# A change to a kernel

A Trainium2 kernel in raw Bass. Each change is traced through the code before it is run; then its result is given, and at the end why.

## The inputs

From the reference program:

~~~python
kernel_name = 'mk_perceiver_d1_seqx_r4_1ae3d5'
~~~

The reference program's inputs, by name, type and shape:

~~~text
x: float32 [2, 64, 256]
ctx_1024: float32 [2, 1024, 256]
L0_xattn_Wq: float32 [256, 1024]
L0_xattn_Wkv: float32 [256, 2048]
L0_xattn_null_key: float32 [64]
L0_xattn_null_value: float32 [64]
L0_xattn_Wout: float32 [1024, 256]
L0_xattn_bout: float32 [256]
L0_attn_Wq: float32 [256, 256]
L0_attn_Wk: float32 [256, 256]
L0_attn_Wv: float32 [256, 512]
L0_attn_Wg: float32 [256, 512]
L0_attn_Wgk1: float32 [256, 16]
L0_attn_Wgk2: float32 [16, 256]
L0_attn_bgk2: float32 [256]
L0_attn_Wo: float32 [512, 256]
L0_attn_g_norm_weight: float32 [128]
L0_ffn_wg: float32 [256, 8]
L0_ffn_fc1_w: float32 [8, 1024, 256]
L0_ffn_fc1_b: float32 [8, 1024]
L0_ffn_fc2_w: float32 [8, 1024, 256]
L0_ffn_fc2_b: float32 [8, 256]
L0_ffn_ln_gamma: float32 [256]
L0_ffn_ln_beta: float32 [256]
~~~

## The kernel

This version passes the check below. Parts that the changes do not touch are left out, as marked.

~~~python
from contextlib import ExitStack
import numpy as np
import concourse.bass as bass
from concourse import mybir
F32 = mybir.dt.float32
F32R = mybir.dt.float32r
BF16 = mybir.dt.bfloat16
F16 = mybir.dt.float16
U32 = mybir.dt.uint32
ALU = mybir.AluOpType
ACT = mybir.ActivationFunctionType
AX = mybir.AxisListType
P = 128
B, S, D = 2, 64, 256
NK = 1024
H, DH = 16, 64
INNER = H * DH
DC = D // P
CK = 256
NC = NK // CK
KT = CK // P
G = 2
HG = H // G
PG = HG // 2
NPAIR = H // 2
PK = PG // KT
LH, LDK, LDV, LR = 4, 64, 128, 16
UNIT = 1024.0
SCORE_SCALE = DH ** -0.5 / UNIT ** 2
LEVELS = [32, 16, 8, 4, 2, 1]
NL = len(LEVELS)
GATE_NORM = 16.0
E, FH = 8, 1024
FC = FH // P
N_TOK = B * S
CAP = 2 * int(1.25 * ((N_TOK + E - 1) // E))
SLOTS = 64
LN_EPS = 1e-5
GATE_EPS = 1.1920929e-07
assert B * S == P and CAP <= SLOTS
C_EYE, C_ONES, C_STRICT, C_IOTA8, C_FIRST, C_MASK, C_DECAY, C_SLOT = 0, 128, 256, 384, 392, 400, 784, 1552
C_WIDTH = C_SLOT + E * SLOTS
# ... lines 43 to 50 left out
    for n, half in enumerate(LEVELS):
        block, right = t // (2 * half), t // half % 2 == 1
# ... lines 53 to 56 left out
        u, at = t[:, None], t[None, :]
# ... lines 58 to 62 left out
def block_kernel(nc, a, out):
    with ExitStack() as whole:
        def sem(name):
            return whole.enter_context(nc.semaphore(name))
        def alloc(stack, name, shape, dt=F32):
            return stack.enter_context(nc.sbuf_tensor(name, shape, dt))
        ps = whole.enter_context(nc.psum_tensor("ps", [P, 8, 512], F32))
        def keep(name, shape, dt=F32):
            return alloc(whole, name, shape, dt)
        const = keep("const", [P, C_WIDTH])
        eye = const[:, C_EYE:C_EYE + P]
# ... lines 74 to 86 left out
        xnT = keep("xnT", [P, DC, P])
# ... lines 88 to 92 left out
        w_lq = keep("w_lq", [P, DC, LH * LDK])
        w_lk = keep("w_lk", [P, DC, LH * LDK])
        w_lv = keep("w_lv", [P, DC, LH * LDV])
        w_lg = keep("w_lg", [P, DC, LH * LDV])
# ... lines 97 to 113 left out
        NE = 4
# ... lines 115 to 138 left out
        lin = ExitStack()
        lqT = alloc(lin, "lqT", [P, 2, 2, P])
        lkT = alloc(lin, "lkT", [P, 2, P])
        lowT = alloc(lin, "lowT", [32, P])
        gate = alloc(lin, "gate", [P, 4, LH * LDK])
        lv = alloc(lin, "lv", [P, LH * LDV])
        silu = alloc(lin, "silu", [P, 2, LH * LDV])
        decay = alloc(lin, "decay", [P, 2, NL, P])
        kx = alloc(lin, "kx", [P, 2, NL, P])
        qx = alloc(lin, "qx", [P, 2, NL, 2, 64])
        att = alloc(lin, "att", [P, LH, P])
        lo = alloc(lin, "lo", [P, 3, LH * LDV])
        loT = decay[:, 0, 0:LH]
        lstat = alloc(lin, "lstat", [P, 4, LH])
        lin.close()
        moe = whole
        top = alloc(moe, "top", [P, E])
        top_idx = alloc(moe, "top_idx", [P, E], U32)
        below = alloc(moe, "below", [P, E])
# ... lines 158 to 240 left out
        qk_psum = sem("qk_psum")
        qk_ready = sem("qk_ready")
        v_psum = sem("v_psum")
        v_ready = sem("v_ready")
        g_psum = sem("g_psum")
        gln_ready = sem("gln_ready")
        g_ready = sem("g_ready")
        dec_psum = sem("dec_psum")
        dec_ready = sem("dec_ready")
        gtanh_ready = sem("gtanh_ready")
        kx_ready = sem("kx_ready")
        kx_pool = sem("kx_pool")
        gain_ready = sem("gain_ready")
        own_psum = sem("own_psum")
        qx_ready = sem("qx_ready")
        lev_psum = sem("lev_psum")
        att_ready = sem("att_ready")
# ... lines 258 to 290 left out
        NU = len(units)
        STEPS = NU * KT
        AHEAD = KT + 1
        def mix_bank(half, g):
            return 2 * half + g
        K_BANK, S_BANK = 4, 6
        NULL_BANK = (3, 0)
        Y_BANK = (2, 5)
        def den_bank(g):
            return (4, 6)[g]
        def value_bank(g):
            return (5, 7)[g]
        def w_k_piece(w, i):
            return w[:, i // KT, :, (i % KT) * PK * P:(i % KT + 1) * PK * P]
        block = whole.enter_context(nc.Block())
        @block.sync
        def _(sp):
            def load_ctxT(n):
                if n >= 2:
                    if n == 2:
                        sp.wait_ge(first_ready, 1)
                    else:
                        sp.wait_ge(ctxT_ready, n - 2)
                cols = slice(n * CK, (n + 1) * CK)
                sp.dma_start(stage_t[:, n % 2], a["ctxT"][:, cols].rearrange("(c p) n -> p c n", p=P)).then_inc(ld_ctxT[n], 16)
            def load_ctx(n):
                if n >= 2:
                    sp.wait_ge(ctx_ready, n - 1)
                rows = slice(n * CK, (n + 1) * CK)
                sp.dma_start(stage_n[:, n % 2], a["ctx"][rows].rearrange("(t p) d -> p t d", p=P)).then_inc(ld_ctx[n], 16)
            def load_wk(i):
                sp.dma_start(w_k_piece(w_k_stage, i),
                             a["Wkv"][:, i * PK * P:(i + 1) * PK * P].rearrange("(c p) n -> p c n", p=P)).then_inc(ld_wk[i], 16)
            def chunked(name, p=P):
                return a[name].rearrange("(c p) n -> p c n", p=p)
            def in_each_row(name):
                return a[name].rearrange("(o d) -> o d", o=1).broadcast_to([P, a[name].shape[0]])
# ... lines 328 to 348 left out
            def spread_queries(g):
                sp.wait_ge(q_low, g + 1)
                for r in range(2):
                    for half in range(2):
                        sp.dma_start(q_two[64 * half:64 * half + 64, g, r],
                                     q_split[64 * r:64 * r + 64, g]).then_inc(ld_q[g], 16)
# ... lines 355 to 366 left out
            sp.dma_start(w_lv[:], chunked("lWv")).then_inc(ld_lin, 16)
            sp.dma_start(w_lg[:], chunked("lWg")).then_inc(ld_lin, 16)
            sp.dma_start(w_lo[:], chunked("lWo")).then_inc(ld_lin, 16)
            sp.dma_start(w_gk1[:], chunked("Wgk1")).then_inc(ld_lin, 16)
# ... lines 371 to 392 left out
        def _(pool):
            nc.gpsimd.memset(warmer[:], 0.5).then_inc(warmer_ready, 1)
            nc.gpsimd.memset(minus_half[:], -0.5).then_inc(half_ready, 1)
            pool.wait_ge(half_ready, 1)
            def low_part(dst, full, high):
                return nc.gpsimd.tensor_tensor(dst, full, high.bitcast(F32), ALU.subtract)
            def low_wk(i):
                pool.wait_ge(wk_high, i + 1)
                low_part(w_k_piece(w_k_l, i), w_k_piece(w_k_stage, i), w_k_piece(w_k_h, i)).then_inc(wk_ready[i], 1)
            def low_ctxT(n):
                pool.wait_ge(ctxT_high, n)
                low_part(ctxT_l[:, n % 2], stage_t[:, n % 2], ctxT_h[:, n % 2]).then_inc(ctxT_ready, 1)
            def low_ctx(n):
                pool.wait_ge(ctx_high, n + 1)
                low_part(ctx_l[:, n % 2], stage_n[:, n % 2], ctx_h[:, n % 2]).then_inc(ctx_ready, 1)
            for n in range(3):
                pool.wait_ge(var_ready, n + 1)
                nc.gpsimd.tensor_tensor(stat[:, n, 9:10], stat[:, n, 8:9], minus_half[:, 0:1], ALU.pow).then_inc(rstd_ready, 1)
                if n == 0:
                    nc.gpsimd.memset(ex_sum[:], 0.0).then_inc(zero_ready, 1)
                    low_wk(2)
                    low_wk(3)
                    low_ctxT(1)
                    pool.wait_ge(zero_ready, 1)
                    pool.wait_ge(ctxT_ready, 1)
                    pool.wait_ge(null_ready, 2)
                    for r in range(2):
                        row = slice(64 * r, 64 * r + 1)
                        heads = ex_sum[row].rearrange("p (j r) b q -> p r j (b q)", r=2)[:, r]
                        nc.gpsimd.tensor_copy(heads, null_ex[row]).then_inc(null_sums, 1)
                    pool.wait_ge(null_sums, 2)
                    low_ctx(0)
                    for n in range(1, B * NC):
                        low_ctx(n)
                        if n + 1 < B * NC:
                            low_ctxT(n + 1)
                    pool.wait_ge(ld_null_v, 16)
                    nc.gpsimd.tensor_scalar(null_ex[:], null_ex[:], null_v[:], None, ALU.mult).then_inc(null_values, 1)
                    pool.wait_ge(ld_const, 16)
                    nc.gpsimd.tensor_copy(strict_b[:], strict).then_inc(triangle_ready, 1)
                    nc.gpsimd.tensor_copy(ones_b[:], ones).then_inc(triangle_ready, 1)
                    pool.wait_ge(wo_psum, 1)
                    nc.gpsimd.memset(lowT[:], 1.0).then_inc(zero_ready, 1)
                    nc.gpsimd.memset(lqT[:], 0.0).then_inc(zero_ready, 1)
                if n == 1:
                    pool.wait_ge(qk_ready, 3)
                    for pair, first, last in ((1, 0, 4), (0, 4, NL), (1, 4, NL)):
                        pool.wait_ge(dec_ready, 2 if first == 0 else 3)
                        nc.gpsimd.tensor_tensor(kx[:, pair, first:last], decay[:, pair, first:last],
                                                lkT[:, pair].unsqueeze(1).broadcast_to([P, last - first, P]),
                                                ALU.mult).then_inc(kx_pool, 1)
                    pool.wait_ge(ms_ready, 1)
                    nc.gpsimd.tensor_tensor(lstat[:, 2], lstat[:, 1], minus_half[:], ALU.pow).then_inc(lr_ready, 1)
                if n == 2:
                    nc.gpsimd.memset(hT[:], 0.0).then_inc(zero_ready, 1)
            pool.wait_ge(var_ready, 4)
            nc.gpsimd.tensor_tensor(stat[:, 3, 9:10], stat[:, 3, 8:9], minus_half[:, 0:1], ALU.pow).then_inc(rstd_ready, 1)
        @block.scalar
        def _(act):
            seq = [0]
            def link(ins):
                seq[0] += 1
                ins.then_inc(act_seq, 1)
                act.wait_ge(act_seq, seq[0])
            def copy(dst, src, done):
                nc.scalar.activation(dst, src, ACT.Copy).then_inc(done, 1)
            def split_wk(i):
                act.wait_ge(ld_wk[i], 16)
                copy(w_k_piece(w_k_h, i), w_k_piece(w_k_stage, i), wk_high)
            def keys_tanh(kp):
# ... lines 463 to 469 left out
                for r in range(2):
                    rows = slice(64 * r, 64 * r + 64)
                    nc.scalar.activation(keys[rows, u % 2, PK * i:PK * (i + 1), r],
                                         full[rows].rearrange("p (j n) -> p j n", j=PK), ACT.Copy,
                                         scale=UNIT).then_inc(k_high, 1)
            split_wk(0)
            act.wait_ge(ld_ctxT[0], 16)
# ... lines 477 to 481 left out
            for j in range(2):
                act.wait_ge(q_psum, j + 1)
                src = ps[:, 1 + j].rearrange("p (j t) -> p j t", t=P)
                nc.scalar.activation(qT[:, 4 * j:4 * j + 4], src, ACT.Tanh).then_inc(q_tanh, 1)
                split_wk(2 + j)
            keys_tanh(1)
            for j in range(2):
                act.wait_ge(null_psum, j + 1)
                nc.scalar.activation(null_ex[:, 4 * j:4 * j + 4], ps[:, NULL_BANK[j]].rearrange("p (j t) -> p j t", t=P),
                                     ACT.Exp, scale=DH ** -0.5).then_inc(null_ready, 1)
            keys_tanh(2)
            for s in range(STEPS):
# ... lines 494 to 498 left out
                nc.scalar.activation(ex_h[:, r], full, ACT.Exp, scale=SCORE_SCALE)
                nc.scalar.activation(full, full, ACT.Exp, scale=SCORE_SCALE).then_inc(e_ready, 1)
                if s + AHEAD < STEPS:
                    keys_tanh(s + AHEAD)
# ... lines 503 to 508 left out
            act.wait_ge(xnT_psum, 2)
            copy(xnT[:], ps[:, 0, 0:DC * P].rearrange("p (c t) -> p c t", c=DC), xnT_ready)
            act.wait_ge(logit_psum, 1)
            link(nc.scalar.activation(gate[:, 0], ps[:, 3, D:2 * D], ACT.Abs))
            link(nc.scalar.activation(gate[:, 1], gate[:, 0], ACT.Exp, scale=-1.0))
            nc.scalar.activation(gate[:, 2], gate[:, 1], ACT.Ln, bias=1.0).then_inc(gln_ready, 1)
            for pair in range(2):
                act.wait_ge(dec_psum, pair + 1)
                nc.scalar.activation(decay[:, pair, 0:4], ps[:, 6 + pair].rearrange("p (l t) -> p l t", t=P), ACT.Exp,
                                     scale=1.0 / GATE_NORM).then_inc(dec_ready, 1)
            act.wait_ge(dec_psum, 3)
            nc.scalar.activation(decay[:, :, 4:NL], ps[:, 2].rearrange("p (j l t) -> p j l t", j=2, t=P), ACT.Exp,
                                 scale=1.0 / GATE_NORM).then_inc(dec_ready, 1)
            act.preload_act_table_set("exp_and_others")
            act.wait_ge(v_psum, 1)
            copy(lv[:], ps[:, 4], v_ready)
            act.wait_ge(g_psum, 1)
            nc.scalar.activation(silu[:, 0], ps[:, 5], ACT.Tanh, scale=0.5).then_inc(gtanh_ready, 1)
            for h in range(LH):
                act.wait_ge(lo_psum, h // 2 + 1)
# ... lines 529 to 536 left out
            act.wait_ge(below_ready, 1)
            nc.scalar.activation(top_exp[:], below[:], ACT.Exp, accum_out=gate_sum[:, 0:1]).then_inc(top_exp_ready, 1)
            act.wait_ge(xd_psum, 1)
            copy(xd[:, :, 0:P], ps[:, 6, 0:DC * P].rearrange("p (c n) -> p c n", c=DC), xd_ready)
            for n in range(E // 2):
# ... lines 542 to 549 left out
                for half in range(2):
# ... lines 551 to 553 left out
                    nc.scalar.activation(ht[:, 4 * half:4 * half + 4], hu[:, 4 * half:4 * half + 4], ACT.Tanh,
                                         scale=0.5).then_inc(ht_ready, 1)
                if n == 0:
                    act.wait_ge(gatedT_psum, 1)
                    copy(gatedT[:], ps[:, 3].rearrange("p (n t) -> p n t", t=P), gatedT_ready)
        @block.vector
        def _(dve):
            V = nc.vector
            seq = [0]
            def link(ins):
                seq[0] += 1
                ins.then_inc(dve_seq, 1)
                dve.wait_ge(dve_seq, seq[0])
            def norm_stats(n, src):
                link(V.bn_stats(stat[:, n, 0:6], src))
                link(V.bn_aggr(stat[:, n, 6:8], stat[:, n, 0:6]))
                V.tensor_scalar(stat[:, n, 8:9], stat[:, n, 7:8], LN_EPS, None, ALU.add).then_inc(var_ready, 1)
            def normalise(n, dst, src):
                dve.wait_ge(rstd_ready, n + 1)
                return V.tensor_scalar(dst, src, stat[:, n, 6:7], stat[:, n, 9:10], ALU.subtract, ALU.mult)
            def low_part(dst, full, high):
                return V.tensor_tensor(dst, full, high.bitcast(F32), ALU.subtract)
            def split_wk(i):
                dve.wait_ge(wk_high, i + 1)
                low_part(w_k_piece(w_k_l, i), w_k_piece(w_k_stage, i), w_k_piece(w_k_h, i)).then_inc(wk_ready[i], 1)
            def high_ctxT(n):
                dve.wait_ge(ld_ctxT[n], 16)
                if n >= 2:
                    dve.wait_ge(k_psum, G * KT * (n - 1))
                V.tensor_copy(ctxT_h[:, n % 2], stage_t[:, n % 2]).then_inc(ctxT_high, 1)
            def high_ctx(n):
                dve.wait_ge(ld_ctx[n], 16)
                if n >= 2:
                    dve.wait_ge(mix_done, G * KT * (n - 1))
                V.tensor_copy(ctx_h[:, n % 2], stage_n[:, n % 2]).then_inc(ctx_high, 1)
            def split_queries(g):
                dve.wait_ge(q_tanh, g + 1)
                full = qT[:, PG * g:PG * (g + 1)]
                V.tensor_scalar(q_split[:, g, 0], full, UNIT, None, ALU.mult).then_inc(q_high, 1)
                dve.wait_ge(q_high, g + 1)
                V.scalar_tensor_tensor(out=q_split[:, g, 1], in0=full, scalar=UNIT, in1=q_split[:, g, 0], op0=ALU.mult,
                                       op1=ALU.subtract).then_inc(q_low, 1)
            def low_keys(kp):
                u, i = divmod(kp, KT)
                for r in range(2):
                    mine, other = slice(64 * r, 64 * r + 64), slice(64 - 64 * r, 128 - 64 * r)
                    dve.wait_ge(k_high, 2 * kp + r + 1)
                    V.scalar_tensor_tensor(out=keys[other, u % 2, PK * i:PK * (i + 1), r],
                                           in0=ps[mine, K_BANK + kp % 2].rearrange("p (j n) -> p j n", j=PK), scalar=UNIT,
                                           in1=keys[mine, u % 2, PK * i:PK * (i + 1), r], op0=ALU.mult,
                                           op1=ALU.subtract).then_inc(k_ready, 1)
            def evacuate(u):
                b, c, g = units[u]
                dve.wait_ge(mix_done, KT * (u + 1))
                for half in range(DC):
                    V.tensor_copy(mixT[:, half, HG * g:HG * (g + 1), b, :],
                                  ps[:, mix_bank(half, g)].rearrange("p (h q) -> p h q", q=S)).then_inc(mixT_ready, 1)
            def add_to_sum(s):
                b, c, g = units[s // KT]
                total = ex_sum[:, HG * g:HG * (g + 1), b, :]
                if s == 0:
                    dve.wait_ge(null_sums, 2)
                else:
                    dve.wait_ge(esum_ready, s)
                V.tensor_tensor(total, total, ps[:, S_BANK + s % 2].rearrange("p (h q) -> p h q", q=S),
                                ALU.add).then_inc(esum_ready, 1)
# ... lines 620 to 625 left out
            dve.wait_ge(xnT_psum, 1)
            V.tensor_copy(xnT[:], ps[:, 0, 0:DC * P].rearrange("p (c t) -> p c t", c=DC)).then_inc(xnT_ready, 1)
            split_wk(1)
            split_queries(0)
# ... lines 630 to 663 left out
            for g in range(G):
# ... lines 665 to 668 left out
                dve.wait_ge(share_ready, g + 1)
                V.tensor_tensor(mine, mine, share[:, g], ALU.mult).then_inc(o_ready, 1)
            dve.wait_ge(wo_psum, 1)
            norm_stats(1, ps[:, 2, 0:D])
            normalise(1, xn[:], ps[:, 2, 0:D]).then_inc(xn_ready, 1)
            V.tensor_copy(x1[:], ps[:, 2, 0:D]).then_inc(x1_ready, 1)
            dve.wait_ge(low_psum, 1)
            dve.wait_ge(zero_ready, 3)
            V.tensor_copy(lowT[0:LR], ps[0:LR, 3, 0:P]).then_inc(low_ready, 1)
            dve.wait_ge(qk_psum, 1)
            qk = ps[:, 1].rearrange("p (w j t) -> p w j t", w=2, j=2)
            def scaled_queries(r):
                rows = slice(64 * r, 64 * r + 64)
                V.tensor_scalar(lqT[rows, :, r, :], qk[rows, 0], LDK ** -0.5, None, ALU.mult).then_inc(qk_ready, 1)
            scaled_queries(0)
            dve.wait_ge(gln_ready, 1)
            V.scalar_tensor_tensor(out=gate[:, 3], in0=ps[:, 3, D:2 * D], scalar=0.0, in1=gate[:, 2], op0=ALU.min,
                                   op1=ALU.subtract).then_inc(g_ready, 1)
            scaled_queries(1)
            V.tensor_copy(lkT[:], qk[:, 1]).then_inc(qk_ready, 1)
            dve.wait_ge(qk_ready, 3)
            def decayed_queries(pair, levels):
                for n in levels:
                    half = LEVELS[n]
                    right = lqT[:, pair].rearrange("p r (m w l) -> p r m w l", w=2, l=half)[:, :, :, 1, :]
                    dec = decay[:, pair, n].rearrange("p (m w l) -> p m w l", w=2, l=half)[:, :, 1, :]
                    dec = dec.unsqueeze(1).broadcast_to([P, 2, 64 // half, half])
                    V.tensor_tensor(qx[:, pair, n].rearrange("p r (m l) -> p r m l", l=half), right, dec,
                                    ALU.mult).then_inc(qx_ready, 1)
            dve.wait_ge(dec_ready, 1)
            V.tensor_tensor(kx[:, 0, 0:4], decay[:, 0, 0:4], lkT[:, 0].unsqueeze(1).broadcast_to([P, 4, P]),
                            ALU.mult).then_inc(kx_ready, 1)
            decayed_queries(0, range(4))
            dve.wait_ge(dec_ready, 2)
            decayed_queries(1, range(4))
            dve.wait_ge(dec_ready, 3)
            for pair in range(2):
                decayed_queries(pair, range(4, NL))
            dve.wait_ge(own_psum, 1)
            for pair in range(2):
                V.tensor_tensor(att[:, 2 * pair:2 * pair + 2], ps[:, 0, 256 * pair:256 * pair + 256].rearrange("p (h t) -> p h t", t=P),
                                eye.unsqueeze(1).broadcast_to([P, 2, P]), ALU.mult).then_inc(att_ready, 1)
            for n, half in enumerate(LEVELS):
                dve.wait_ge(lev_psum, 1 + n // 2)
                for pair in range(2):
                    at = 256 * (n % 2) + 128 * pair
                    src = ps[:, (1, 6, 7)[n // 2], at:at + 128].rearrange("p (h m l) -> p h m l", h=2, l=half)
                    mask = const[:, C_MASK + 64 * n:C_MASK + 64 * n + 64].bitcast(U32).rearrange("p (m l) -> p m l", l=half)
                    mask = mask.unsqueeze(1).broadcast_to([P, 2, 64 // half, half])
                    dst = att[:, 2 * pair:2 * pair + 2].rearrange("p h (m w l) -> p h m w l", w=2, l=half)[:, :, :, 1, :]
                    dve.wait_ge(att_ready, 2 * n + pair + 1)
                    V.copy_predicated(dst, mask, src).then_inc(att_ready, 1)
            dve.wait_ge(gtanh_ready, 1)
            link(V.scalar_tensor_tensor(out=silu[:, 1], in0=silu[:, 0], scalar=1.0, in1=ps[:, 5], op0=ALU.add,
                                        op1=ALU.mult))
            V.tensor_tensor(lo[:, 1].rearrange("p (h d) -> p h d", d=LDV),
                            silu[:, 1].rearrange("p (h d) -> p h d", d=LDV),
                            gnorm[:].unsqueeze(1).broadcast_to([P, LH, LDV]), ALU.mult).then_inc(gain_ready, 1)
            dve.wait_ge(sq_ready, 4)
            V.tensor_scalar(lstat[:, 1], lstat[:, 0], 4.0 / LDV, 4.0 * LN_EPS, ALU.mult, ALU.add).then_inc(ms_ready, 1)
            dve.wait_ge(lr_ready, 1)
            dve.wait_ge(gain_ready, 1)
            for h in range(LH):
                V.scalar_tensor_tensor(out=lo[:, 2, h * LDV:(h + 1) * LDV],
                                       in0=ps[:, 2 + h // 2, (h % 2) * LDV:(h % 2 + 1) * LDV],
                                       scalar=lstat[:, 2, h:h + 1], in1=lo[:, 1, h * LDV:(h + 1) * LDV],
                                       op0=ALU.mult, op1=ALU.mult).then_inc(lo_ready, 1)
            dve.wait_ge(lw_psum, 1)
            norm_stats(2, ps[:, 4, 0:D])
# ... lines 738 to 746 left out
            V.tensor_tensor(pick[:], iota8.unsqueeze(1).broadcast_to([P, 2, E]),
                            top_idx[:, 0:2].unsqueeze(2).broadcast_to([P, 2, E]), ALU.is_equal).then_inc(pick_ready, 1)
            V.tensor_scalar(below[:], top[:], top[:, 0:1], None, ALU.subtract).then_inc(below_ready, 1)
            dve.wait_ge(loc_psum, 1)
            places = ps[:, 2, 0:2 * E].rearrange("p (k e) -> p k e", k=2)
# ... lines 752 to 759 left out
            def one_hot(cols):
                link(V.tensor_scalar(onehot[:, cols], slot_no[:, cols], slot[:, 0:1], None, ALU.is_equal))
                V.scalar_tensor_tensor(out=onehot[:, cols], in0=slot_no[:, cols], scalar=slot[:, 1:2],
                                       in1=onehot[:, cols].bitcast(F32), op0=ALU.is_equal, op1=ALU.add).then_inc(oh_ready, 1)
# ... lines 764 to 773 left out
            def gated_one_hot():
                for k in range(2):
                    ins = V.tensor_scalar(gated[:, k], slot_no, slot[:, k:k + 1], gates[:, k:k + 1], ALU.is_equal,
                                          ALU.mult)
                link(ins)
                V.tensor_tensor(gated[:, 0], gated[:, 0], gated[:, 1], ALU.add).then_inc(gated_ready, 1)
            dve.wait_ge(zero_ready, 4)
            def bias_and_silu(n):
                for half in range(2):
# ... lines 783 to 787 left out
                    V.tensor_tensor(hu[:, chunks],
                                    ps[:, 6 + half].rearrange("p (c e s) -> p c e s", c=4, e=2)[:, :, :, 0:CAP],
                                    bias.broadcast_to([P, 4, 2, CAP]), ALU.add).then_inc(hu_ready, 1)
                for half in range(2):
                    chunks = slice(4 * half, 4 * half + 4)
# ... lines 793 to 797 left out
            def rows_out(n):
                dve.wait_ge(y_psum, n + 1)
                if n >= 2:
                    dve.wait_ge(c_psum, n - 1)
                V.scalar_tensor_tensor(out=ysb[:, n % 2], in0=ps[:, Y_BANK[n % 2], 0:D], scalar=0.5, in1=b2[:, n],
                                       op0=ALU.mult, op1=ALU.add).then_inc(y_ready, 1)
# ... lines 804 to 821 left out
        def _(pe):
            MM = nc.tensor.matmul
            def warm(n, bank):
                for _ in range(n):
                    MM(ps[:, bank], warmer[:, 0:P], warmer[:], start=True, stop=True)
            def transpose_xn(n):
                pe.wait_ge(xn_ready, n + 1)
                for c in range(DC):
                    last = nc.tensor.transpose(ps[:, 0, c * P:(c + 1) * P], xn[:, c * P:(c + 1) * P], eye)
                last.then_inc(xnT_psum, 1)
            def split_product(dst, lhs, rhs, start, stop):
                parts = [(0, 0), (0, 1), (1, 0)]
                for m, (i, j) in enumerate(parts):
                    last = MM(dst, lhs[i], rhs[j], start=start and m == 0, stop=stop and m == len(parts) - 1)
                return last
# ... lines 837 to 884 left out
            def denominators(g):
                pe.wait_ge(esum_ready, STEPS - (G - 1 - g) * KT)
                for j in range(PG):
                    for r in range(2):
                        h = HG * g + 2 * j + r
                        last = MM(ps[64 * r:64 * r + 64, den_bank(g), j * P:(j + 1) * P], ones[:, 0:DH],
                                  ex_sum[:, h].rearrange("p b q -> p (b q)"), start=True, stop=True)
                last.then_inc(den_psum, 1)
            def values(g):
                pe.wait_ge(mixT_ready, G * DC)
                pe.wait_ge(mixT_last, DC * (g + 1))
                pe.wait_ge(ld_wv, 32)
                for j in range(PG):
                    for half in range(DC):
                        for r in range(2):
                            h = HG * g + 2 * j + r
                            last = MM(ps[64 * r:64 * r + 64, value_bank(g), j * P:(j + 1) * P],
                                      w_v[:, half, h * DH:(h + 1) * DH],
                                      mixT[:, half, h].rearrange("p b q -> p (b q)"), start=half == 0,
                                      stop=half == DC - 1)
                last.then_inc(o_psum, 1)
            def output(g):
                if g == 0:
                    pe.wait_ge(x0_ready, 1)
                    pe.wait_ge(mixT_last, DC)
                    MM(ps[:, 2, 0:D], eye, x0[:], start=True, stop=False)
                pe.wait_ge(o_ready, g + 1)
                for n in range(4 * g, 4 * g + 4):
                    last = MM(ps[:, 2, 0:D], mixedT[:, n], w_out[:, n], start=False, stop=n == FC - 1)
                if g == G - 1:
                    last.then_inc(wo_psum, 1)
# ... lines 916 to 933 left out
            for j in range(2):
                MM(ps[:, NULL_BANK[j]], null_kt[:], qT[:, 4 * j:4 * j + 4].rearrange("p j t -> p (j t)"), start=True,
                   stop=True).then_inc(null_psum, 1)
            project_keys(2)
            LAG = 2
# ... lines 939 to 951 left out
            denominators(1)
            weighted_sum(STEPS - 1)
            values(0)
            values(1)
            output(0)
            output(1)
            warm(4, 7)
            transpose_xn(1)
            pe.wait_ge(xnT_ready, 2)
            pe.wait_ge(ld_lin, 16 * 8)
            pe.wait_ge(ld_const, 16)
            for c in range(DC):
                last = MM(ps[0:LR, 3, 0:P], w_gk1[:, c], xnT[:, c], start=c == 0, stop=c == DC - 1)
            last.then_inc(low_psum, 1)
            def queries_or_keys(w, weight):
                for j in range(2):
                    for c in range(DC):
                        last = MM(ps[:, 1, (2 * w + j) * P:(2 * w + j + 1) * P], weight[:, c, j * P:(j + 1) * P],
                                  xnT[:, c], start=c == 0, stop=c == DC - 1)
                return last
            queries_or_keys(0, w_lq)
            pe.wait_ge(low_ready, 1)
            MM(ps[:, 3, D:2 * D], lowT[0:LR + 1], w_gk2[0:LR + 1], start=True, stop=True).then_inc(logit_psum, 1)
            queries_or_keys(1, w_lk).then_inc(qk_psum, 1)
            MM(ps[:, 4], xnT[:, 0], w_lv[:, 0], start=True, stop=False)
            MM(ps[:, 5], xnT[:, 0], w_lg[:, 0], start=True, stop=False)
            pe.wait_ge(g_ready, 1)
            for pair in range(2):
                MM(ps[:, 6 + pair], gate[:, 3, pair * P:(pair + 1) * P], const[:, C_DECAY:C_DECAY + 4 * P], start=True,
                   stop=True).then_inc(dec_psum, 1)
            for pair in range(2):
                last = MM(ps[:, 2, 2 * pair * P:2 * (pair + 1) * P], gate[:, 3, pair * P:(pair + 1) * P],
                          const[:, C_DECAY + 4 * P:C_DECAY + NL * P], start=True, stop=True)
            last.then_inc(dec_psum, 1)
            pe.wait_ge(qk_ready, 3)
            for pair in range(2):
                last = MM(ps[:, 0, 2 * pair * P:2 * (pair + 1) * P], lkT[:, pair], lqT[:, pair], start=True, stop=True)
            last.then_inc(own_psum, 1)
            MM(ps[:, 4], xnT[:, 1], w_lv[:, 1], start=False, stop=True).then_inc(v_psum, 1)
            pe.wait_ge(dec_ready, 2)
            for n in range(NL):
                for pair in range(2):
                    if n < 4:
                        if pair == 0:
                            pe.wait_ge(kx_ready, 1)
                        else:
                            pe.wait_ge(kx_pool, 1)
                        pe.wait_ge(qx_ready, 4 * pair + n + 1)
                    else:
                        pe.wait_ge(kx_pool, 2 + pair)
                        pe.wait_ge(qx_ready, 8 + 2 * pair + n - 4 + 1)
                    at = 256 * (n % 2) + 128 * pair
                    last = MM(ps[:, (1, 6, 7)[n // 2], at:at + 128], kx[:, pair, n], qx[:, pair, n], start=True,
                              stop=True)
                if n % 2:
                    last.then_inc(lev_psum, 1)
            MM(ps[:, 5], xnT[:, 1], w_lg[:, 1], start=False, stop=True).then_inc(g_psum, 1)
            pe.wait_ge(v_ready, 1)
            for h in range(LH):
                pe.wait_ge(att_ready, 2 * NL + 1 + h // 2)
                last = MM(ps[:, 2 + h // 2, (h % 2) * LDV:(h % 2 + 1) * LDV], att[:, h], lv[:, h * LDV:(h + 1) * LDV],
                          start=True, stop=True)
                if h % 2:
                    last.then_inc(lo_psum, 1)
            pe.wait_ge(x1_ready, 1)
            MM(ps[:, 4, 0:D], eye, x1[:], start=True, stop=False)
# ... lines 1018 to 1039 left out
            MM(ps[:, 2, 0:2 * E], strict_b[:], pick[:].rearrange("p k e -> p (k e)"), start=True, stop=False,
               skip_group_check=True)
            MM(ps[:, 2, E:2 * E], ones_b[:], pick[:, 0], start=False, stop=True, skip_group_check=True).then_inc(loc_psum, 1)
            warm(6, 7)
            def dispatch(dst, c, cols):
                MM(dst, xn_h[:, c * P:(c + 1) * P], onehot[:, cols], start=True, stop=False)
                return MM(dst, xn_l[:, c * P:(c + 1) * P], onehot[:, cols], start=False, stop=True)
# ... lines 1047 to 1053 left out
            def up(n):
                for j in range(2):
                    pe.wait_ge(ld_exp[2 * n + j], 32)
                for half in range(2):
                    if n:
                        pe.wait_ge(hid_ready, 2 * (n - 1) + half + 1)
                    for c in range(DC):
                        for j in range(2):
                            e = 2 * n + j
                            last = MM(ps[SLOTS * j:SLOTS * (j + 1), half], xd[:, c, e * SLOTS:(e + 1) * SLOTS],
                                      w1[e][:, c, half * 512:(half + 1) * 512], start=c == 0, stop=c == DC - 1)
                    last.then_inc(f1_psum, 1)
            def turn(n):
                for half in range(2):
                    pe.wait_ge(hid_ready, 2 * n + half + 1)
                    if n:
                        pe.wait_ge(hu_ready, 2 * (n - 1) + half + 1)
                    for c in range(4):
                        last = nc.tensor.transpose(ps[:, 6 + half, c * P:(c + 1) * P],
                                                   hid[:, (4 * half + c) * P:(4 * half + c + 1) * P], eye)
                    last.then_inc(hidT_psum, 1)
            def down(n):
                pe.wait_ge(hT_ready, 2 * n + 2)
                if n >= 2:
                    pe.wait_ge(y_ready, n - 1)
                for c in range(FC):
                    for j in range(2):
                        last = MM(ps[SLOTS * j:SLOTS * (j + 1), Y_BANK[n % 2], 0:D], hT[:, n % 2, c, j], w2[2 * n + j][:, c],
                                  start=c == 0, stop=c == FC - 1)
                last.then_inc(y_psum, 1)
            def combine(n):
                pe.wait_ge(y_ready, n + 1)
                if n == 0:
                    pe.wait_ge(gatedT_ready, 1)
                MM(ps[:, 4, 0:D], gatedT[:, n], ysb[:, n % 2], start=False, stop=n == E // 2 - 1).then_inc(c_psum, 1)
# ... lines 1089 to 1112 left out
_PLAIN = {
# ... lines 1114 to 1118 left out
def kernel(**inputs):
# ... lines 1120 to 1132 left out
    arrays["null_k"], arrays["null_v"] = null_k, np.tile(v["L0_xattn_null_value"], 2)[:, None]
# ... lines 1134 to 1136 left out
    for name, x in arrays.items():
        feed[f"in_{name}"] = x = np.ascontiguousarray(x)
        a[name] = nc.dram_tensor(f"in_{name}", x.shape, mybir.dt.from_np(x.dtype), kind="ExternalInput").ap()
    out = nc.dram_tensor("out_x", (P, D), F32, kind="ExternalOutput").ap()
# ... lines 1141 to 1144 left out
~~~

## The check

Each version is built for the chip and then run in the instruction-level simulator with its race detector on. The run must end, and the outputs must be finite and agree with the reference within bounds. A version can fail by a data race, a semaphore race, a deadlock, NaN or inf, wrong values, a read of memory that it has not written, or a refusal by the build. The simulator fills memory that was never written with NaN and refuses most reads of bytes that still belong to an earlier tile.

## Change 1, to the kernel above

~~~diff
--- before.py
+++ after.py
@@ -143,12 +143,13 @@
         gate = alloc(lin, "gate", [P, 4, LH * LDK])
         lv = alloc(lin, "lv", [P, LH * LDV])
         silu = alloc(lin, "silu", [P, 2, LH * LDV])
-        decay = alloc(lin, "decay", [P, 2, NL, P])
+        decay_p1 = alloc(lin, "decay_p1", [P, 4, P])
+        decay_rest = alloc(lin, "decay_rest", [P, 2, NL - 4, P])
         kx = alloc(lin, "kx", [P, 2, NL, P])
-        qx = alloc(lin, "qx", [P, 2, NL, 2, 64])
+        qx = alloc(lin, "qx", [P, 2, NL, 2, P])
         att = alloc(lin, "att", [P, LH, P])
-        lo = alloc(lin, "lo", [P, 3, LH * LDV])
-        loT = decay[:, 0, 0:LH]
+        lo = qx[:].rearrange("p j n r t -> p (j n r t)").rearrange("p (k d) -> p k d", d=LH * LDV)
+        loT = decay_p1
         lstat = alloc(lin, "lstat", [P, 4, LH])
         lin.close()
         moe = whole
@@ -247,6 +248,8 @@
         g_ready = sem("g_ready")
         dec_psum = sem("dec_psum")
         dec_ready = sem("dec_ready")
+        dec_copy = sem("dec_copy")
+        lk_ready = sem("lk_ready")
         gtanh_ready = sem("gtanh_ready")
         kx_ready = sem("kx_ready")
         kx_pool = sem("kx_pool")
@@ -435,10 +438,11 @@
                     nc.gpsimd.memset(lowT[:], 1.0).then_inc(zero_ready, 1)
                     nc.gpsimd.memset(lqT[:], 0.0).then_inc(zero_ready, 1)
                 if n == 1:
-                    pool.wait_ge(qk_ready, 3)
+                    pool.wait_ge(lk_ready, 1)
                     for pair, first, last in ((1, 0, 4), (0, 4, NL), (1, 4, NL)):
-                        pool.wait_ge(dec_ready, 2 if first == 0 else 3)
-                        nc.gpsimd.tensor_tensor(kx[:, pair, first:last], decay[:, pair, first:last],
+                        pool.wait_ge(dec_copy, 1 if first == 0 else 2)
+                        dec = decay_p1[:] if first == 0 else decay_rest[:, pair]
+                        nc.gpsimd.tensor_tensor(kx[:, pair, first:last], dec,
                                                 lkT[:, pair].unsqueeze(1).broadcast_to([P, last - first, P]),
                                                 ALU.mult).then_inc(kx_pool, 1)
                     pool.wait_ge(ms_ready, 1)
@@ -512,13 +516,18 @@
             link(nc.scalar.activation(gate[:, 0], ps[:, 3, D:2 * D], ACT.Abs))
             link(nc.scalar.activation(gate[:, 1], gate[:, 0], ACT.Exp, scale=-1.0))
             nc.scalar.activation(gate[:, 2], gate[:, 1], ACT.Ln, bias=1.0).then_inc(gln_ready, 1)
-            for pair in range(2):
-                act.wait_ge(dec_psum, pair + 1)
-                nc.scalar.activation(decay[:, pair, 0:4], ps[:, 6 + pair].rearrange("p (l t) -> p l t", t=P), ACT.Exp,
-                                     scale=1.0 / GATE_NORM).then_inc(dec_ready, 1)
+            act.wait_ge(qk_psum, 1)
+            copy(lkT[:], ps[:, 1].rearrange("p (w j t) -> p w j t", w=2, j=2)[:, 1], lk_ready)
+            def decay_exp(dst, bank, done):
+                nc.scalar.activation(dst, ps[:, bank], ACT.Exp, scale=1.0 / GATE_NORM).then_inc(done, 1)
+            act.wait_ge(dec_psum, 1)
+            decay_exp(ps[:, 6], 6, dec_ready)
+            act.wait_ge(dec_psum, 2)
+            decay_exp(decay_p1[:].rearrange("p l t -> p (l t)"), 7, dec_copy)
+            decay_exp(ps[:, 7], 7, dec_ready)
             act.wait_ge(dec_psum, 3)
-            nc.scalar.activation(decay[:, :, 4:NL], ps[:, 2].rearrange("p (j l t) -> p j l t", j=2, t=P), ACT.Exp,
-                                 scale=1.0 / GATE_NORM).then_inc(dec_ready, 1)
+            decay_exp(decay_rest[:].rearrange("p j l t -> p (j l t)"), 2, dec_copy)
+            decay_exp(ps[:, 2], 2, dec_ready)
             act.preload_act_table_set("exp_and_others")
             act.wait_ge(v_psum, 1)
             copy(lv[:], ps[:, 4], v_ready)
@@ -675,49 +684,45 @@
             dve.wait_ge(low_psum, 1)
             dve.wait_ge(zero_ready, 3)
             V.tensor_copy(lowT[0:LR], ps[0:LR, 3, 0:P]).then_inc(low_ready, 1)
-            dve.wait_ge(qk_psum, 1)
             qk = ps[:, 1].rearrange("p (w j t) -> p w j t", w=2, j=2)
             def scaled_queries(r):
                 rows = slice(64 * r, 64 * r + 64)
                 V.tensor_scalar(lqT[rows, :, r, :], qk[rows, 0], LDK ** -0.5, None, ALU.mult).then_inc(qk_ready, 1)
-            scaled_queries(0)
             dve.wait_ge(gln_ready, 1)
             V.scalar_tensor_tensor(out=gate[:, 3], in0=ps[:, 3, D:2 * D], scalar=0.0, in1=gate[:, 2], op0=ALU.min,
                                    op1=ALU.subtract).then_inc(g_ready, 1)
+            dve.wait_ge(qk_psum, 1)
+            scaled_queries(0)
             scaled_queries(1)
-            V.tensor_copy(lkT[:], qk[:, 1]).then_inc(qk_ready, 1)
-            dve.wait_ge(qk_ready, 3)
-            def decayed_queries(pair, levels):
-                for n in levels:
-                    half = LEVELS[n]
-                    right = lqT[:, pair].rearrange("p r (m w l) -> p r m w l", w=2, l=half)[:, :, :, 1, :]
-                    dec = decay[:, pair, n].rearrange("p (m w l) -> p m w l", w=2, l=half)[:, :, 1, :]
-                    dec = dec.unsqueeze(1).broadcast_to([P, 2, 64 // half, half])
-                    V.tensor_tensor(qx[:, pair, n].rearrange("p r (m l) -> p r m l", l=half), right, dec,
-                                    ALU.mult).then_inc(qx_ready, 1)
+            dve.wait_ge(qk_ready, 2)
+            dve.wait_ge(lk_ready, 1)
+            def decayed_queries(pair, first, dec):
+                count = dec.shape[1]
+                V.tensor_tensor(qx[:, pair, first:first + count], dec.unsqueeze(2).broadcast_to([P, count, 2, P]),
+                                lqT[:, pair].unsqueeze(1).broadcast_to([P, count, 2, P]), ALU.mult).then_inc(qx_ready, 1)
+            def in_bank(bank):
+                return ps[:, bank].rearrange("p (l t) -> p l t", t=P)
             dve.wait_ge(dec_ready, 1)
-            V.tensor_tensor(kx[:, 0, 0:4], decay[:, 0, 0:4], lkT[:, 0].unsqueeze(1).broadcast_to([P, 4, P]),
+            V.tensor_tensor(kx[:, 0, 0:4], in_bank(6), lkT[:, 0].unsqueeze(1).broadcast_to([P, 4, P]),
                             ALU.mult).then_inc(kx_ready, 1)
-            decayed_queries(0, range(4))
+            decayed_queries(0, 0, in_bank(6))
             dve.wait_ge(dec_ready, 2)
-            decayed_queries(1, range(4))
+            decayed_queries(1, 0, in_bank(7))
             dve.wait_ge(dec_ready, 3)
-            for pair in range(2):
-                decayed_queries(pair, range(4, NL))
+            decayed_queries(0, 4, in_bank(2)[:, 0:2])
+            decayed_queries(1, 4, in_bank(2)[:, 2:4])
             dve.wait_ge(own_psum, 1)
-            for pair in range(2):
-                V.tensor_tensor(att[:, 2 * pair:2 * pair + 2], ps[:, 0, 256 * pair:256 * pair + 256].rearrange("p (h t) -> p h t", t=P),
-                                eye.unsqueeze(1).broadcast_to([P, 2, P]), ALU.mult).then_inc(att_ready, 1)
+            V.tensor_tensor(att[:], ps[:, 0].rearrange("p (h t) -> p h t", t=P), eye.unsqueeze(1).broadcast_to([P, LH, P]),
+                            ALU.mult).then_inc(att_ready, 1)
             for n, half in enumerate(LEVELS):
                 dve.wait_ge(lev_psum, 1 + n // 2)
-                for pair in range(2):
-                    at = 256 * (n % 2) + 128 * pair
-                    src = ps[:, (1, 6, 7)[n // 2], at:at + 128].rearrange("p (h m l) -> p h m l", h=2, l=half)
-                    mask = const[:, C_MASK + 64 * n:C_MASK + 64 * n + 64].bitcast(U32).rearrange("p (m l) -> p m l", l=half)
-                    mask = mask.unsqueeze(1).broadcast_to([P, 2, 64 // half, half])
-                    dst = att[:, 2 * pair:2 * pair + 2].rearrange("p h (m w l) -> p h m w l", w=2, l=half)[:, :, :, 1, :]
-                    dve.wait_ge(att_ready, 2 * n + pair + 1)
-                    V.copy_predicated(dst, mask, src).then_inc(att_ready, 1)
+                at = 256 * (n % 2)
+                src = ps[:, (1, 6, 7)[n // 2], at:at + 256].rearrange("p (h m l) -> p h m l", h=LH, l=half)
+                mask = const[:, C_MASK + 64 * n:C_MASK + 64 * n + 64].bitcast(U32).rearrange("p (m l) -> p m l", l=half)
+                mask = mask.unsqueeze(1).broadcast_to([P, LH, 64 // half, half])
+                dst = att[:].rearrange("p h (m w l) -> p h m w l", w=2, l=half)[:, :, :, 1, :]
+                dve.wait_ge(att_ready, n + 1)
+                V.copy_predicated(dst, mask, src).then_inc(att_ready, 1)
             dve.wait_ge(gtanh_ready, 1)
             link(V.scalar_tensor_tensor(out=silu[:, 1], in0=silu[:, 0], scalar=1.0, in1=ps[:, 5], op0=ALU.add,
                                         op1=ALU.mult))
@@ -955,26 +960,26 @@
             values(1)
             output(0)
             output(1)
-            warm(4, 7)
+            warm(10, 7)
             transpose_xn(1)
+            warm(2, 7)
             pe.wait_ge(xnT_ready, 2)
             pe.wait_ge(ld_lin, 16 * 8)
             pe.wait_ge(ld_const, 16)
             for c in range(DC):
                 last = MM(ps[0:LR, 3, 0:P], w_gk1[:, c], xnT[:, c], start=c == 0, stop=c == DC - 1)
             last.then_inc(low_psum, 1)
-            def queries_or_keys(w, weight):
-                for j in range(2):
-                    for c in range(DC):
-                        last = MM(ps[:, 1, (2 * w + j) * P:(2 * w + j + 1) * P], weight[:, c, j * P:(j + 1) * P],
-                                  xnT[:, c], start=c == 0, stop=c == DC - 1)
+            def query_or_key(w, weight, j):
+                for c in range(DC):
+                    last = MM(ps[:, 1, (2 * w + j) * P:(2 * w + j + 1) * P], weight[:, c, j * P:(j + 1) * P],
+                              xnT[:, c], start=c == 0, stop=c == DC - 1)
                 return last
-            queries_or_keys(0, w_lq)
+            query_or_key(0, w_lq, 0)
             pe.wait_ge(low_ready, 1)
             MM(ps[:, 3, D:2 * D], lowT[0:LR + 1], w_gk2[0:LR + 1], start=True, stop=True).then_inc(logit_psum, 1)
-            queries_or_keys(1, w_lk).then_inc(qk_psum, 1)
-            MM(ps[:, 4], xnT[:, 0], w_lv[:, 0], start=True, stop=False)
-            MM(ps[:, 5], xnT[:, 0], w_lg[:, 0], start=True, stop=False)
+            query_or_key(0, w_lq, 1)
+            query_or_key(1, w_lk, 0)
+            query_or_key(1, w_lk, 1).then_inc(qk_psum, 1)
             pe.wait_ge(g_ready, 1)
             for pair in range(2):
                 MM(ps[:, 6 + pair], gate[:, 3, pair * P:(pair + 1) * P], const[:, C_DECAY:C_DECAY + 4 * P], start=True,
@@ -983,32 +988,38 @@
                 last = MM(ps[:, 2, 2 * pair * P:2 * (pair + 1) * P], gate[:, 3, pair * P:(pair + 1) * P],
                           const[:, C_DECAY + 4 * P:C_DECAY + NL * P], start=True, stop=True)
             last.then_inc(dec_psum, 1)
-            pe.wait_ge(qk_ready, 3)
+            pe.wait_ge(qk_ready, 2)
+            pe.wait_ge(lk_ready, 1)
             for pair in range(2):
                 last = MM(ps[:, 0, 2 * pair * P:2 * (pair + 1) * P], lkT[:, pair], lqT[:, pair], start=True, stop=True)
             last.then_inc(own_psum, 1)
+            def level(pair, n):
+                half, at = LEVELS[n], 256 * (n % 2) + 128 * pair
+                right = qx[:, pair, n].rearrange("p r (m w l) -> p r m w l", w=2, l=half)[:, :, :, 1, :]
+                return MM(ps[:, (1, 6, 7)[n // 2], at:at + 128], kx[:, pair, n], right, start=True, stop=True)
+            pe.wait_ge(kx_ready, 1)
+            pe.wait_ge(qx_ready, 1)
+            for n in range(4):
+                level(0, n)
+            MM(ps[:, 4], xnT[:, 0], w_lv[:, 0], start=True, stop=False)
             MM(ps[:, 4], xnT[:, 1], w_lv[:, 1], start=False, stop=True).then_inc(v_psum, 1)
-            pe.wait_ge(dec_ready, 2)
-            for n in range(NL):
-                for pair in range(2):
-                    if n < 4:
-                        if pair == 0:
-                            pe.wait_ge(kx_ready, 1)
-                        else:
-                            pe.wait_ge(kx_pool, 1)
-                        pe.wait_ge(qx_ready, 4 * pair + n + 1)
-                    else:
-                        pe.wait_ge(kx_pool, 2 + pair)
-                        pe.wait_ge(qx_ready, 8 + 2 * pair + n - 4 + 1)
-                    at = 256 * (n % 2) + 128 * pair
-                    last = MM(ps[:, (1, 6, 7)[n // 2], at:at + 128], kx[:, pair, n], qx[:, pair, n], start=True,
-                              stop=True)
+            pe.wait_ge(kx_pool, 1)
+            pe.wait_ge(qx_ready, 2)
+            for n in range(4):
+                last = level(1, n)
                 if n % 2:
                     last.then_inc(lev_psum, 1)
+            MM(ps[:, 5], xnT[:, 0], w_lg[:, 0], start=True, stop=False)
+            for pair in range(2):
+                pe.wait_ge(kx_pool, 2 + pair)
+                pe.wait_ge(qx_ready, 3 + pair)
+                for n in range(4, NL):
+                    last = level(pair, n)
+            last.then_inc(lev_psum, 1)
             MM(ps[:, 5], xnT[:, 1], w_lg[:, 1], start=False, stop=True).then_inc(g_psum, 1)
             pe.wait_ge(v_ready, 1)
             for h in range(LH):
-                pe.wait_ge(att_ready, 2 * NL + 1 + h // 2)
+                pe.wait_ge(att_ready, NL + 1)
                 last = MM(ps[:, 2 + h // 2, (h % 2) * LDV:(h % 2 + 1) * LDV], att[:, h], lv[:, h * LDV:(h + 1) * LDV],
                           start=True, stop=True)
                 if h % 2:
~~~

### Trace

**1. The diff, hunk by hunk.**
- Alloc: `decay` [P,2,6,P] becomes `decay_p1` [P,4,P] and `decay_rest` [P,2,2,P]. `qx` widens to [P,2,6,2,P]. `lo` becomes a view of `qx`, and `loT` becomes `decay_p1`.
- Semaphores: `dec_copy` and `lk_ready` are added.
- Pool: waits on `lk_ready` 1 and `dec_copy` 1, 2, and reads `decay_p1` and `decay_rest`.
- ACT: takes over the `lkT` copy from bank 1. Exp runs in place in banks 6, 7 and 2, with SBUF copies from banks 7 and 2.
- DVE: the `qk_psum` wait moves and the `lkT` copy goes. `kx` and `qx` read banks 6, 7 and 2. The `att` ops merge, so `att_ready` counts change.
- PE, first hunk: more `warm` into bank 7, `query_or_key` is split up, and the first matmuls of banks 4 and 5 leave.
- PE, second hunk: waits on `qk_ready` 2 and `lk_ready` 1, a new `level` order, and `dec_ready` 2 is removed.

**2. Space.** In fp32 words per partition, `decay` goes from 1536 to 512+512, `qx` from 1536 to 3072, and `lo` from 1536 to 0. The old sum is 4608 and the new sum is 4096, so the stack shrinks by 2 KiB. `lo` is 3072/512 = 6 rows, of which 1 and 2 are used in the printed lines.

**3. Bank 1, ACT against DVE.**
- ACT runs `act.wait_ge(qk_psum, 1)` and then `copy(lkT[:], ps[:, 1]...[:, 1], lk_ready)`, reading columns 256..511 on all partitions.
- DVE runs `dve.wait_ge(qk_psum, 1)` and then `scaled_queries(0)` and `(1)`, reading columns 0..255.
- Is either read ordered behind the other? `dve.wait_ge(lk_ready, 1)` stands after both `scaled_queries` calls, and ACT never waits on `qk_ready`. Nothing printed orders them.
- The Trainium skill, "PSUM — Partial Sum Buffer", states that two engines on one bank and quadrant at once collide, read against read and at disjoint columns included.
- Before the change DVE alone read this bank after `qk_psum`. This is a new unordered pair of engines on bank 1.

**4. Bank 6.**
- PE writes it, `dec_psum` = 1. ACT runs `decay_exp(ps[:, 6], 6, dec_ready)`, `dec_ready` = 1.
- DVE waits `dec_ready` 1, then reads it for `kx[:, 0, 0:4]` (`kx_ready` 1) and `decayed_queries(0, 0, ...)` (`qx_ready` 1).
- PE waits on both before `level(0, n)`. Here n = 2 writes columns 0..127 and n = 3 writes columns 256..383 of bank 6.
- Both DVE reads have finished by then, so `pe.wait_ge(qx_ready, 1)` together with the `kx_ready` wait closes this.

**5. Bank 7, ACT against itself.**
- After `act.wait_ge(dec_psum, 2)`, the first instruction reads `ps[:, 7]` into `decay_p1` and increments `dec_copy`.
- The next instruction, `decay_exp(ps[:, 7], 7, dec_ready)`, reads and overwrites the same 512 columns.
- Is the write ordered after the earlier read has completed? No `link` and no `act.wait_ge(dec_copy, 1)` lies between them.
- The PSUM page calls the ScalarE queue strict FIFO, which fixes issue order. The Trainium skill does not say that an earlier read has completed before the next instruction writes.
- This write-after-read has no semaphore and occurs on every schedule. Elsewhere the ACT code uses `link` between dependent instructions on `gate`.

**6. Bank 2, the same pattern.** After `dec_psum` 3, `decay_exp(decay_rest..., 2, dec_copy)` is followed at once by `decay_exp(ps[:, 2], 2, dec_ready)`, again with no wait.
- The DVE side holds. `dve.wait_ge(dec_ready, 3)` precedes `in_bank(2)[:, 0:2]` and `[:, 2:4]`.
- PE writes pair 0 at columns 0..255 and pair 1 at 256..511, which matches the `(j l t)` order.
- The later `lo` matmul into bank 2 waits `att_ready` 7. That follows `lev_psum` 3, which follows `qx_ready` 4, so it is ordered.

**7. Later writes to bank 7.**
- `level(pair, 4..5)` writes bank 7. For pair 0, PE has passed `qx_ready` 2 (the DVE read of bank 7) and waits `qx_ready` 3.
- The ACT in-place write is covered through `dec_ready` 2, which DVE waited on before `qx_ready` 2. This also replaces the removed `pe.wait_ge(dec_ready, 2)`.
- `qx_ready` is incremented four times by DVE only, and the waits are 1, 2, 3, 4, which agrees.
- `warm(10, 7)` and `warm(2, 7)` write the bank that `warm(4, 7)` wrote, after `output(1)` waited `o_ready` 2. The reader of `value_bank(1)` is partly left out.

**8. Banks 1 and 6, PE against the predicated copies.**
- In `level(1, n)`, `lev_psum` becomes 1 after n = 1 and 2 after n = 3.
- At `lev_psum` 1, DVE reads bank 1 while PE writes bank 6.
- At `lev_psum` 2, DVE reads bank 6 while PE writes banks 5 and 7. At 3 it reads bank 7. The banks differ each time.
- `level(0, 0)` overwrites bank 1 after `qk_ready` 2 and `lk_ready` 1, so both earlier readers are done.
- Every `level` has `start=True, stop=True`, so no accumulation is lost.
- The open group in bank 5 has only bank 7 matmuls between its two halves.

**9. Counts.**
- `att_ready`: 1 from the `eye` product, then n = 0 waits 1 and gives 2, n = 3 waits 4, n = 5 waits 6 and gives 7 = `NL + 1`. This matches the PE wait.
- `qk_ready` reaches 2, and DVE and PE wait 2.
- `dec_copy` reaches 2, and Pool waits 1, 2, 2.
- `kx_pool` reaches 3, and PE waits 1, 2, 3.
- Is there a cycle? ACT waits `qk_psum` after `gln_ready`. PE raises `qk_psum` before waiting `g_ready`, which needs only `gln_ready`. `v_psum` needs `qx_ready` 1, which needs `dec_ready` 1, issued earlier on ACT. No cycle forms.

**10. Aliases and operands.**
- `lo[:, 1]` covers words 512..1023 of `qx`. DVE writes it after `gtanh_ready`, which follows `g_psum`, the matmul issued after all `level` calls. The Trainium skill, "TensorE: Matmul & The Clock Gate", states that matmuls end in program order, so their `qx` reads are over.
- `qx` is fully written: pairs 0 and 1, levels 0..3 and 4..5.
- The writers of `lo[:, 0]` and `loT` are left out.
- Each new DVE op has one PSUM input, and Pool reads SBUF only.
- `right` has free dims r, m and l, giving 2 × 64 = 128 columns, which fits the output slice.
- At `half` = 1 the moving operand is strided. This is new, and no printed line refuses it.

**11. Weighing.** Counts, shapes and space agree, and there is no deadlock. The first unordered access in program order is the ACT and DVE pair on bank 1 (step 3). Both hang on `qk_psum` 1, and whether they overlap in time depends on the schedule. The back-to-back read and in-place write on bank 7 (step 5), then on bank 2 (step 6), lack a semaphore on every schedule and rank highest. A build refusal of the strided operand is a lesser possibility. The forecast is a data race in PSUM.

Verdict before the run: it fails with a data race (chance of passing: 22 in 100).

### Result

The version failed with a data race.

~~~text
PsumBankConflict: PSUM bank conflict (core 0): Activation READ(ps) and the earlier DVE READ(ps) both use PSUM bank 1, partitions 0-31, and nothing orders them: the earlier instruction is DVE instruction #174 and engine Activation is only synchronized with DVE instructions through #172.
Prior Instruction I-1041 : DVE TensorScalarPtr wait:S[qk_psum]>=1 out=[dt.float32@lqT_set:[[512, 64], [256, 2], [1, 128]]] in=[dt.float32@ps_set+512:[[4096, 64], [1, 256]], 0.125] op0=AluOpType.mult reverse0=False op1=AluOpType.bypass reverse1=False apply_transpose=False is_tensor_scalar_addr=False is_scalar_tensor_tensor=False is_tensor_tensor_scan=False negate_second_output=False  update:S[qk_ready]++1
Current Instruction I-571 : ACT Activation wait:S[qk_psum]>=1 out=[dt.float32@lkT_set:[[256, 128], [1, 256]]] in=[dt.float32@ps_set+768:[[4096, 128], [1, 256]], 0, 1, 0] func=ActivationFunctionType.Copy  update:S[lk_ready]++1
~~~

## Trying a fix

Step 3 found this fault. DVE instruction #174, at ps_set+512, is `scaled_queries(0)`; ACT's I-571, at ps_set+768, is the `lkT` copy. Both use bank 1 on `qk_psum` 1. Moving DVE's existing `lk_ready` wait ahead of both query reads supplies the order.

~~~diff
--- before.py
+++ after.py
@@ -693,8 +693,8 @@
                                    op1=ALU.subtract).then_inc(g_ready, 1)
             dve.wait_ge(qk_psum, 1)
+            dve.wait_ge(lk_ready, 1)
             scaled_queries(0)
             scaled_queries(1)
             dve.wait_ge(qk_ready, 2)
-            dve.wait_ge(lk_ready, 1)
             def decayed_queries(pair, first, dec):
                 count = dec.shape[1]
~~~

Both DVE reads of bank 1 now follow ACT's copy. No cycle arises: ACT needs `qk_psum`, which PE raises before it waits for `g_ready`. No count or size changes. The reads followed by in-place exponentials in banks 7 and 2 resemble the passing `ex_h` and `full` pair, so they should pass. The remaining risk is the new `qx` and `lo` alias with its left-out users. Chance of passing: 86 in 100.

The patched version passed the check.

The pass confirms that the moved `lk_ready` wait cures the bank 1 fault; the patched version was not run on a chip. The patch gives up the overlap of ACT's key copy with DVE's two query reads, and keeps the rest of the change. Placing the keys in a bank that no other engine uses in that window would also mend it and keep that overlap. The forecast's remark on the left-out users of `lo` rested on unseen lines.

## Why change 1 failed

The rule comes from the Trainium skill, "PSUM — Partial Sum Buffer": two engines on one bank and quadrant at once collide, even read against read at disjoint columns. In the original kernel the copy was `V.tensor_copy(lkT[:], qk[:, 1])`, so DVE alone read the bank at this point. A chip would be harmed where the reads overlap in time: the page reports status 1004 and mostly wrong data for the readers (not run here).

The trace in hindsight. Step 3 decided it. Step 11 ranked it wrongly: the in-place Exp pairs on banks 7 and 2 "rank highest" is false, since the bank 1 pair is the reported fault. That its overlap in time depends on the schedule was no ground to rank it lower: the message objects that "nothing orders them". The same-engine pairs of steps 5 and 6 stand unchanged in the patched version, so the checker does not object to them; their behaviour on a chip is not run. The printed ACT code already had this pattern before the change, where `full` is read into `ex_h[:, r]` and then overwritten in place. The strided `right` operand of step 10 builds. Steps 7 and 10 leaned on left-out lines: the reader of `value_bank(1)` and the writers of `lo[:, 0]` and `loT`.

To carry over. When a PSUM read moves from one engine to another, list every other engine that touches the same bank and quadrant in that window. Require a semaphore between them, or a separate bank or quadrant, even for two reads of disjoint columns.
